# A change to a kernel

A Trainium2 kernel in raw Bass. Each change is traced through the code before it is run; then its result is given, and at the end why.

## The inputs

From the reference program:

~~~python
kernel_name = 'mk_decoder_preln_d1_seqx_r4_0f9587'
~~~

The reference program's inputs, by name, type and shape:

~~~text
x: float32 [4, 512, 512]
ctx_512: float32 [4, 512, 128]
L0_attn_wq_w: float32 [512, 512]
L0_attn_wq_b: float32 [512]
L0_attn_wk_w: float32 [512, 128]
L0_attn_wk_b: float32 [128]
L0_attn_wv_w: float32 [512, 128]
L0_attn_wv_b: float32 [128]
L0_attn_o_w: float32 [512, 512]
L0_attn_o_b: float32 [512]
L0_xattn_W: float32 [1, 256]
L0_xattn_b: float32 [1]
L0_ffn_gate_w: float32 [8, 512]
L0_ffn_w1: float32 [8, 512, 704]
L0_ffn_w2: float32 [8, 352, 512]
L0_ffn_sw1: float32 [352, 512]
L0_ffn_sw2: float32 [352, 512]
L0_ffn_sw3: float32 [512, 352]
~~~

## The kernel

This version passes the check below. Parts that the changes do not touch are left out, as marked.

~~~python
from contextlib import ExitStack
import concourse.bass as bass
from concourse import mybir
F32 = mybir.dt.float32
F16 = mybir.dt.float16
BF16 = mybir.dt.bfloat16
I32 = mybir.dt.int32
U32 = mybir.dt.uint32
ALU = mybir.AluOpType
ACT = mybir.ActivationFunctionType
AX = mybir.AxisListType
B, T, D = 4, 512, 512
P = 128
NT = T // P
KC = D // P
HEADS, KVH, DK = 16, 4, 32
REP = HEADS // KVH
CTX = 128
NE, FF = 8, 352
TOK = B * T
TT = TOK // P
RT = (2 * TOK + NE * (P - 1)) // P
# ... lines 23 to 27 left out
WSCALE = 256.0
# ... lines 29 to 34 left out
SLAB = 3
# ... lines 36 to 51 left out
    def __init__(self, eng, sem, base=0):
        self.eng, self.sem, self.base, self.n = eng, sem, base, 0
    def link(self, ins, carrier=None):
# ... lines 55 to 60 left out
def decoder_kernel(nc, x, ctx, wq, wk, wv, bqk, bv, wo, bo, wi, wj, b_x, gate, w1, w2, cosT, sinT,
                   out, h3d, xsd, x3d, disp, yd):
# ... lines 63 to 66 left out
    with ExitStack() as stack:
# ... lines 68 to 71 left out
        W = sb("W", [P, (NE + 1) * WN], F16)
        ident = sb("ident", [P, P], F32)
        stage = sb("stage", [P, W1N + W2N], F32)
        arena = sb("arena", [P, ARENA], F32)
        used = {"w": SLAB * WN // 2, "a": 0}
        Wf = W[:, :].bitcast(F32)
        def take(where, n):
            o = used[where]
            used[where] = o + n
            assert used[where] <= ((NE + 1) * WN // 2 if where == "w" else ARENA), (where, used)
            return (Wf if where == "w" else arena)[:, o:o + n]
# ... lines 83 to 88 stand in the diff
        xlo = xparts[:, KC * T // 2:].bitcast(F16).rearrange("p (k t) -> p k t", k=KC)
        oT_hi, oT_lo = xhi, xlo
        wqkv_hi = take16("w", KC * NQKV).rearrange("p (k n) -> p k n", k=KC)
        wqkv_lo = take16("w", KC * NQKV).rearrange("p (k n) -> p k n", k=KC)
        wo_hi = take16("w", KC * D).rearrange("p (k n) -> p k n", k=KC)
        wo_lo = take16("w", KC * D).rearrange("p (k n) -> p k n", k=KC)
        pT = take("w", 4 * 2 * T).rearrange("p (s h q) -> p s h q", s=4, h=2)
        cos_sb = take("w", T)
        sin_sb = take("w", T)
        th = take("w", NT * T).rearrange("p (t m) -> p t m", t=NT)
        wo_stage = th
        Qst = take16("w", HEADS * T).rearrange("p (h t) -> p h t", h=HEADS)
        qk_hi = take16("w", 5 * T).rearrange("p (c t) -> p c t", c=5)
        qk_lo = take16("w", 5 * T).rearrange("p (c t) -> p c t", c=5)
        ctx_sb = take("w", NT * CTX).rearrange("p (t d) -> p t d", t=NT)
        ctxT = take("w", T)
        bo_sb = take("w", D)
        bv_sb = take("w", P)
        wj_sb = take("w", P)
        V = take("w", NT * P).rearrange("p (t d) -> p t d", t=NT)
        ones32 = take("w", DK)
        mk = take("w", P // 2).bitcast(BF16)
        identb = take("w", P // 2).bitcast(BF16)
# ... lines 112 to 127 stand in the diff
        qb = take("a", 2 * T).rearrange("p (s t) -> p s t", s=2)
        t1 = take("a", 2 * T).rearrange("p (s t) -> p s t", s=2)
        sh = take("a", T)
        rot = take("a", T)
        recip = rot
        Vn = sh.rearrange("p (t d) -> p t d", t=NT)
        zero = take("a", D)
        nm_hi = take16("a", T)
        nm_lo = take16("a", T)
        ps = stack.enter_context(nc.psum_tensor("ps", [P, 8, 512], F32))
# ... lines 138 to 151 left out
        st_out = sem("st_out")
# ... lines 153 to 165 left out
        sj_ps = sem("sj_ps")
# ... lines 167 to 180 left out
        xrb_ok = sem("xrb_ok")
        op_ps = sem("op_ps")
        x2_ok = sem("x2_ok")
        x3_ok = sem("x3_ok")
        h3_ok = sem("h3_ok")
        whi_ok = sem("whi_ok")
        wlo_ok = sem("wlo_ok")
        row_in = [sem(f"row_in{i}") for i in range(B)]
# ... lines 189 to 199 left out
        blo_ok = sem("blo_ok")
# ... lines 201 to 209 left out
        lg_ok = sem("lg_ok")
        g_in = sem("g_in")
        g_ok = sem("g_ok")
        bconst = sem("bconst")
# ... lines 214 to 232 left out
        table_ok = sem("table_ok")
        ub = {"o": 0}
        def takeb(n):
            o = ub["o"]
            ub["o"] = o + n
# ... lines 238 to 265 stand in the diff
        idx_f = takeb(2 * TT).rearrange("p (c t) -> p c t", c=2)
        w12 = takeb(2 * TT).rearrange("p (c t) -> p c t", c=2)
        slot_f = takeb(2 * TT).rearrange("p (c t) -> p c t", c=2)
        slot_i = takeb(2 * TT).bitcast(I32).rearrange("p (c t) -> p c t", c=2)
        zs = takeb(4 * TT).rearrange("p (c t) -> p c t", c=4)
# ... lines 271 to 279 stand in the diff
        ge = Wf[:, fb0 + 4 * D:fb0 + 8 * D].rearrange("p (s c d) -> p s c d", s=2, c=2)
        fin = stage[:, 4 * D:6 * D].rearrange("p (s d) -> p s d", s=2)
        xs = stage[:, 6 * D:8 * D].rearrange("p (s d) -> p s d", s=2)
        def static(v):
            return isinstance(v, int)
        def w_cols(off, o, n, rows_=P):
            return W[0:rows_, off + o:off + o + n] if static(off) else W[0:rows_, bass.ds(off + o, n)]
        def dram_rows(t_, base, n=P):
            return t_[base:base + n, :] if static(base) else t_[bass.ds(base, n), :]
        def pipeline(eng, base, n, step):
            loops = max(0, (n - 6) // 2) if n > ST else 0
            first = 4 if loops else 0
            for i in range(first):
                step(i, (i + base) % 2, i // 2)
            if loops:
                with eng.Fori(0, loops) as j:
                    step(j * 2 + 4, 0, j + 2)
                    step(j * 2 + 5, 1, j + 2)
            for i in range(first + 2 * loops, n + 2):
                step(i, (i + base) % 2, i // 2)
        def batches(eng, stage_fn):
            stage_fn(0)
            with eng.Fori(1, B - 2) as b:
                stage_fn(b)
            stage_fn(B - 2)
            stage_fn(B - 1)
# ... lines 306 to 312 stand in the diff
        def _(sp):
            def load_x(b):
                sp.wait_ge(xt_ok, b * NT)
                sp.dma_start(xb, dram_rows(x_rows, b * T, T).rearrange("(t p) d -> p t d", p=P)).then_inc(x_in, 16)
            def load_ctx(b):
                sp.wait_ge(ctxT_ps, b)
                sp.dma_start(ctx_sb, dram_rows(ctx_rows, b * T, T).rearrange("(t p) d -> p t d", p=P))\
# ... lines 320 to 337 left out
            def load_xr(b):
                sp.wait_ge(st_out, 16 * 2 * NT * b)
                sp.dma_start(xr, dram_rows(x_rows, b * T, T).rearrange("(t p) d -> p t d", p=P)).then_inc(xr_in, 16)
            def store_rows(b):
                for t in range(NT):
                    sp.wait_ge(x3_ok, NT * b + t + 1)
                    sp.dma_start(dram_rows(x3d, b * T + t * P), x2[:, t, :]).then_inc(st_out, 16)
                for t in range(NT):
                    sp.wait_ge(h3_ok, NT * b + t + 1)
                    sp.dma_start(dram_rows(h3d, b * T + t * P), xr[:, t, :]).then_inc(st_out, 16)
            load_x(0)
            for lo, n, src in ((0, D, wq), (D, P, wk), (D + P, P, wv)):
                sp.dma_start(wstage[:, :, lo:lo + n], src.rearrange("(k p) n -> p k n", p=P)).then_inc(wqkv_in, 16)
            for dst, src in ((bqk_sb[:, 0:5], bqk), (cos_sb, cosT), (sin_sb, sinT), (bv_sb, bv), (wj_sb, wj),
                             (wi_sb[:, 0:1], wi), (bx_sb[:, 0:1], b_x), (bo_sb, bo)):
# ... lines 353 to 358 left out
            with sp.Fori(0, RT) as i:
                sp.dma_start(disp[bass.ds(i * P, P), :], zero).then_inc(zeroed, 16)
            def batch(b):
                load_negmax(b)
                if has(b, 2):
                    load_x(b + 2)
                if has(b, -1):
                    store_rows(b - 1)
                load_xr(b)
                if has(b, 1):
# ... lines 369 to 381 stand in the diff
                src, src0 = (disp, 0) if mode == "routed" else (h3d, first * P)
                dst, dst0 = {"shared": (xsd, 0), "routed": (yd, 0), "final": (out_rows, first * P)}[mode]
                def load(i, slot):
                    if not (static(i) and i + fb < 2):
                        sp.wait_ge(bt_ps, i + (base - 1))
                    sp.dma_start(bx[:, slot, :], dram_rows(src, i * P + src0)).then_inc(b_in[slot], 16)
                def step(i, k, h):
                    if not static(i) or i + 2 < n:
                        load(i + 2, k)
                    if not static(i) or i >= 2:
                        sp.wait_ge(y_ok, i + (fb - 1))
                        sp.dma_start(dram_rows(dst, i * P + (dst0 - 2 * P)), yb[:, k, :]).then_inc(y_out[k], 16)
                        if mode == "final":
# ... lines 395 to 397 left out
                    if mode != "routed" and i < n:
                        sp.dma_start(x3b[:, i % 2, :], x3d[(first + i) * P:(first + i + 1) * P, :])\
                            .then_inc(x3_in[i % 2], 16)
                    if mode == "final" and i < n:
                        sp.dma_start(xs[:, i % 2, :], xsd[i * P:(i + 1) * P, :]).then_inc(xs_in[i % 2], 16)
                    if mode == "shared":
# ... lines 404 to 420 stand in the diff
            sp.wait_ge(sc_out[1], 32 * (TT - first_rows))
            tiles(TT + ST, RT, "routed")
            for k in range(2):
                sp.wait_ge(y_out[k], 16 * (ST // 2))
            tiles(TT + ST + RT, ST, "final")
            for k in range(2):
                sp.wait_ge(y_out[k], 16 * ((TT + RT + 1 - k) // 2))
                sp.wait_ge(fin_out[k], 16 * (ST // 2))
        @block.gpsimd
        def _(pool):
            pool.memset(ident[:, :], 0.0).then_inc(pz, 1)
# ... lines 432 to 435 left out
            pool.affine_select(out=ident[:, :], in_=ident[:, :], compare_op=ALU.not_equal, fill=1.0, base=0,
# ... lines 437 to 440 left out
            pool.tensor_copy(identb, ident[:, :]).then_inc(consts_ok, 1)
            def rope_cos(b):
                for k in range(5):
                    pool.wait_ge(qb_ok, 5 * b + k + 1)
                    pool.wait_ge(rope_ok, 5 * b + max(0, k - 1))
                    pool.tensor_tensor(t1[:, k % 2, :], qb[:, k % 2, :], cos_sb, ALU.mult).then_inc(t1_ok, 1)
            def add_bias(b):
                pool.wait_ge(xr_in, 16 * b + 16)
                for t in range(NT):
                    pool.tensor_tensor(xr[:, t, :], xr[:, t, :], bo_sb, ALU.add).then_inc(xrb_ok, 1)
# ... lines 451 to 456 left out
            def load_expert(s):
                for h in range(2):
                    if not (static(s) and s == 0):
                        pool.wait_ge(wlo_ok, s * 2 + (h - 1))
                    src = (w1, w2)[h]
                    src = src[s:s + 1] if static(s) else src[bass.ds(s, 1)]
# ... lines 463 to 478 left out
            pool.wait_ge(st_out, 16 * 2 * NT * B)
# ... lines 480 to 482 left out
            pool.affine_select(out=lt_b, in_=lt_b, compare_op=ALU.is_gt, fill=0.0, base=0,
                               pattern=[[1, P]], channel_multiplier=-1).then_inc(bconst, 1)
            for dst, pattern in ((iota8, [[0, TT], [1, NE]]), (it128, [[0, NE], [P, 16]]), (itile, [[1, RT], [0, NE]])):
                pool.iota(dst, pattern=pattern, base=0, channel_multiplier=0,
                          allow_small_or_imprecise_dtypes=True).then_inc(bconst, 1)
# ... lines 488 to 493 stand in the diff
            for k in range(2):
                pool.wait_ge(y_out[k], 16 * ((ST + RT + 1 - k) // 2))
            pool.wait_ge(dn_ps, ST + RT)
            for t in range(ST):
                if t >= 2:
                    pool.wait_ge(fin_ok, t - 1)
                    pool.wait_ge(y_ok, ST + RT + t - 1)
                for c in range(2):
                    pool.indirect_dma_start(gd[:, t % 2, c, :], None, yd[:, :],
                                            bass.IndirectOffsetOnAxis(ap=slot_i[:, c, ST + t:ST + t + 1], axis=0))\
                        .then_inc(gd_in[t % 2], 16)
                for c in range(2):
                    pool.indirect_dma_start(ge[:, t % 2, c, :], None, yd[:, :],
                                            bass.IndirectOffsetOnAxis(ap=slot_i[:, c, t:t + 1], axis=0))\
                        .then_inc(ge_in[t % 2], 16)
        @block.scalar
        def _(a):
            def project(b):
                a.wait_ge(proj_ok, 7 * b)
                for t in range(NT):
                    a.wait_ge(xt_ok, NT * b + t + 1)
                    a.activation(xhi[:, :, t * P:(t + 1) * P],
                                 ps[:, XT_BANK[t], :].rearrange("p (k t) -> p k t", k=KC), ACT.Copy).then_inc(xhi_ok, 1)
                if static(b) and b == 0:
                    a.wait_ge(par_in, 16 * NPAR)
                for k in range(5):
                    a.wait_ge(proj_ok, 7 * b + k + 1)
                    a.wait_ge(rope_ok, 5 * b + max(0, k - 1))
                    a.activation(qb[:, k % 2, :], ps[:, PROJ_BANK[k], :], ACT.Identity,
                                 bias=bqk_sb[:, CHUNK[k]:CHUNK[k] + 1], scale=1.0 / WSCALE).then_inc(qb_ok, 1)
            def context(b):
                a.wait_ge(ctxT_ps, b + 1)
                a.activation(ctxT, ps[:, 4, :], ACT.Copy).then_inc(ctxT_ok, 1)
                a.wait_ge(sj_ps, b + 1)
                a.wait_ge(sib_ok, b + 1)
                a.wait_ge(x3_ok, NT * b)
                if static(b) and b == 0:
                    a.wait_ge(wo_ok, 1)
                for t in range(NT):
                    a.activation(th[:, t, :], ps[:, 4, :], ACT.Tanh, bias=sib[:, t:t + 1], scale=0.5).then_inc(th_ok, 1)
# ... lines 534 to 549 left out
            def high_part(s, half):
                o, dst, n, _ = halves[half]
                if static(s) and s > SLAB:
                    a.wait_ge(stage_sp[half], (s - SLAB) * 16)
                    if s >= NE - 1:
                        a.wait_ge(sc_out[0], 32 * first_rows)
                    if s == NE:
                        a.wait_ge(sc_out[1], 32 * (TT - first_rows))
                else:
                    a.wait_ge(stage_in[half], s * 16 + 16)
                a.activation(w_cols(s * WN, dst, n), stage[:, o:o + n], ACT.Copy, scale=WSCALE).then_inc(whi_ok, 1)
            a.wait_ge(wqkv_in, 48)
            a.activation(wqkv_hi[:, :, 0:D], wstage[:, :, 0:D], ACT.Copy, scale=WSCALE)
            a.activation(wqkv_hi[:, :, D:NQKV], wstage[:, :, D:NQKV], ACT.Copy, scale=WSCALE).then_inc(wqkv_hi_ok, 1)
# ... lines 564 to 570 left out
            a.activation(wo_hi, wo_stage, ACT.Copy, scale=WSCALE).then_inc(wo_hi_ok, 1)
            def batch(b):
# ... lines 573 to 576 left out
                context(b)
                if has(b, 1):
                    copy_values(b + 1)
                    for half in range(2):
                        high_part(b, half)
            batches(a, batch)
            def router():
                def step(i, k):
                    a.wait_ge(bt_ps, i + 1)
                    if not static(i) or i >= 2:
                        a.wait_ge(lg_ps, i - 1)
                    a.activation(bhi[:, k, :, :], ps[:, 6 * k, :].rearrange("p (k t) -> p k t", k=KC), ACT.Copy)\
# ... lines 589 to 596 stand in the diff
            def tiles(base, n, mode):
                fb = base - TT
                def hi_part(i, k):
                    a.wait_ge(bt_ps, i + (base + 1))
                    if static(i) and i + fb < 2:
                        a.wait_ge(lg_ps, TT)
                    else:
                        a.wait_ge(up_ps, i + (fb - 1))
                    a.activation(bhi[:, k, :, :], ps[:, 0, :].rearrange("p (k t) -> p k t", k=KC), ACT.Copy)\
                        .then_inc(bhi_ok, 1)
                def step(i, k, h):
                    if not static(i) or i < n:
# ... lines 609 to 611 left out
                        a.activation(sil[:, k, :], ps[:, 1 + 2 * k, 0:FF], ACT.Silu, scale=1.0 / WSCALE)\
# ... lines 613 to 615 left out
                    if not static(i) or 1 <= i <= n:
                        a.wait_ge(at_ps, i + fb)
                        if not static(i) or i + fb >= 3:
                            a.wait_ge(dn_ps, i + (fb - 2))
                        a.activation(ahi[:, 1 - k, :, :], ps[:, 5, 0:3 * P].rearrange("p (k t) -> p k t", k=3), ACT.Copy)\
                            .then_inc(ahi_ok, 1)
                    if mode == "routed" and (not static(i) or i >= 2):
                        a.wait_ge(dn_ps, i + (fb - 1))
                        a.wait_ge(y_out[k], h * 16 + (fb // 2 - 1) * 16)
# ... lines 625 to 639 stand in the diff
        @block.vector
        def _(v):
            def newton(ch, mv_, nw_):
                var, half, tmp, y = (nw_[:, i, :] for i in range(4))
                ch.link(v.tensor_scalar(var, mv_[:, :, 1], EPS, None, ALU.add))
                ch.link(v.tensor_scalar(tmp.bitcast(I32), var.bitcast(I32), 1, None, ALU.arith_shift_right))
                ch.link(v.tensor_scalar(half, var, -0.5, None, ALU.mult))
                ch.link(v.tensor_scalar(y.bitcast(I32), tmp.bitcast(I32), -1, MAGIC, ALU.mult, ALU.add))
                for _ in range(3):
                    ch.link(v.tensor_tensor(tmp, y, y, ALU.mult))
                    ch.link(v.tensor_tensor(tmp, tmp, half, ALU.mult))
                    ch.link(v.scalar_tensor_tensor(out=y, in0=tmp, scalar=1.5, in1=y, op0=ALU.add, op1=ALU.mult))
# ... lines 652 to 660 left out
            def x_stats(b, ch):
                v.wait_ge(x_in, 16 * b + 16)
                norm_stats(ch, xb, stats, mv)
            def x_divide():
                for t in range(NT):
                    v.tensor_scalar(xb[:, t, :], xb[:, t, :], mv[:, t, 0:1], nw[:, 3, t:t + 1], ALU.subtract,
                                    ALU.mult).then_inc(xn_ok, 1)
# ... lines 668 to 699 left out
            def values(b):
                for half in range(2):
                    v.wait_ge(proj_ok, 7 * b + 6 + half)
# ... lines 703 to 707 left out
            def maxima(b):
# ... lines 709 to 717 left out
                v.scalar_tensor_tensor(out=nm_lo[0:HEADS, :], in0=ps[0:HEADS, 5, :], scalar=-1.0,
                                       in1=nm_hi[0:HEADS, :], op0=ALU.mult, op1=ALU.subtract).then_inc(nmlo_ok, 1)
            def normalise(b, c):
                v.wait_ge(pv_ok, PAIRS * b + (8 * c + 8))
                v.wait_ge(oTp_ok, KVH * b + c)
                rc0 = 2 * c + 1
                v.reciprocal(recip, ps[:, GROUP_BANK[c] + 1, :]).then_inc(rc_ok, 1)
                v.wait_ge(rc_ok, b * (2 * KVH) + rc0)
                v.tensor_tensor(recip, ps[:, GROUP_BANK[c], :], recip, ALU.mult).then_inc(oT_ok, 1)
                v.wait_ge(oT_ok, KVH * b + (c + 1))
                v.tensor_copy(oT_hi[:, c, :], recip).then_inc(rc_ok, 1)
                v.wait_ge(rc_ok, b * (2 * KVH) + (rc0 + 1))
                v.tensor_tensor(oT_lo[:, c, :], recip, oT_hi[:, c, :], ALU.subtract).then_inc(oTp_ok, 1)
            def context(b):
                v.wait_ge(si_ps, b + 1)
                v.wait_ge(th_ok, NT * b)
                v.tensor_scalar(sib, ps[:, 5, 0:NT], bx_sb[:, 0:1], 0.5, ALU.add, ALU.mult).then_inc(sib_ok, 1)
            def add_output(b, t):
                if t == 0:
                    v.wait_ge(st_out, 16 * 2 * NT * b)
                v.wait_ge(op_ps, NT * b + (t + 1))
                v.wait_ge(xrb_ok, NT * b + (t + 1))
                v.scalar_tensor_tensor(out=x2[:, t, :], in0=ps[:, OUT_BANK[t], :], scalar=1.0 / WSCALE,
                                       in1=xr[:, t, :], op0=ALU.mult, op1=ALU.add).then_inc(x2_ok, 1)
            def after_chain(b):
                return Chain(v, ch_op, b * N_AFTER)
            def x2_stats(b, ch):
                v.wait_ge(x2_ok, NT * b + NT)
                norm_stats(ch, x2, stats2, mv2)
                newton(ch, mv2, nw2)
                ch.link(v.tensor_tensor(lnB, mv2[:, :, 0], nw2[:, 3, :], ALU.mult))
                v.tensor_scalar(lnA, nw2[:, 3, :], 0.4, 1.0, ALU.mult, ALU.add)
                ch.link(v.tensor_scalar(lnB, lnB, -0.4, 0.3, ALU.mult, ALU.add))
            def form_x3(b, ch):
                v.wait_ge(th_ok, NT * b + NT)
                for t in range(NT):
                    ch.link(v.tensor_scalar(x2[:, t, :], x2[:, t, :], lnA[:, t:t + 1], lnB[:, t:t + 1], ALU.mult,
                                            ALU.add))
                    v.scalar_tensor_tensor(out=x2[:, t, :], in0=th[:, t, :], scalar=0.3, in1=x2[:, t, :],
                                           op0=ALU.mult, op1=ALU.add).then_inc(x3_ok, 1)
            def x3_stats(b, ch):
                v.wait_ge(x3_ok, NT * b + NT)
                norm_stats(ch, x2, stats2, mv2)
                newton(ch, mv2, nw2)
            def form_h3(b, ch):
                for t in range(NT):
                    v.tensor_scalar(xr[:, t, :], x2[:, t, :], mv2[:, t, 0:1], nw2[:, 3, t:t + 1], ALU.subtract,
                                    ALU.mult).then_inc(h3_ok, 1)
                assert ch.n == N_AFTER, ch.n
            def low_part(s, half):
                o, dst, n, _ = halves[half]
                v.wait_ge(whi_ok, s * 2 + (half + 1))
                v.scalar_tensor_tensor(out=w_cols(s * WN, dst + n, n), in0=stage[:, o:o + n], scalar=WSCALE,
                                       in1=w_cols(s * WN, dst, n), op0=ALU.mult, op1=ALU.subtract).then_inc(wlo_ok, 1)
# ... lines 772 to 775 left out
            v.scalar_tensor_tensor(out=wqkv_lo.rearrange("p k n -> p (k n)"), in0=stage[:, 0:KC * NQKV], scalar=WSCALE,
                                   in1=wqkv_hi.rearrange("p k n -> p (k n)"), op0=ALU.mult,
# ... lines 778 to 783 left out
            v.scalar_tensor_tensor(out=wo_lo, in0=wo_stage, scalar=WSCALE, in1=wo_hi, op0=ALU.mult,
                                   op1=ALU.subtract).then_inc(wo_ok, 1)
            def batch(b):
# ... lines 787 to 791 left out
                ch = after_chain(b - 1) if has(b, -1) else None
                if ch:
                    x2_stats(b - 1, ch)
                normalise(b, 0)
                if ch:
                    form_x3(b - 1, ch)
                normalise(b, 1)
                if ch:
# ... lines 800 to 810 stand in the diff
                if has(b, 1):
                    low_part(b, 0)
                add_output(b, 1)
                if has(b, 1):
                    low_part(b, 1)
                add_output(b, 2)
                if has(b, 2):
# ... lines 818 to 855 stand in the diff
                for t in range(TT):
                    ins = v.max(srt[:, t, :], LG[:, t, :])
                rch.link(ins)
                for t in range(TT):
                    ins = v.max_index(sidx[:, t, :], srt[:, t, :], LG[:, t, :])
                rch.link(ins)
                v.tensor_tensor(EX, srt, srt[:, :, 0:1].to_broadcast([P, TT, NE]), ALU.subtract).then_inc(diff_ok, 1)
                for c in range(2):
                    rch.link(v.tensor_copy(idx_f[:, c, :], sidx[:, :, c]))
                for c, one_hot in ((0, M1), (1, M2)):
                    rch.link(v.tensor_tensor(one_hot, iota8, idx_f[:, c, :].unsqueeze(2).to_broadcast([P, TT, NE]),
                                             ALU.is_equal))
                v.tensor_tensor(Mb, M1.rearrange("p t e -> p (t e)"), M2.rearrange("p t e -> p (t e)"), ALU.add)\
                    .then_inc(mb_ok, 1)
            def count_pairs():
                v.wait_ge(cnt_ps, 1)
                tot = ps[:, 7, TT * NE:2 * TT * NE].rearrange("p (t e) -> p t e", t=TT)
                rch.link(v.memset(pre[:, 0, :], 0.0))
                for t in range(1, TT):
                    rch.link(v.tensor_tensor(pre[:, t, :], tot[:, t - 1, :], pre[:, t - 1, :], ALU.add))
                rch.link(v.tensor_tensor(nte[:, 0, :], tot[:, TT - 1, :], pre[:, TT - 1, :], ALU.add))
                rch.link(v.tensor_tensor(cmp, it128, nte[:, 0, :].unsqueeze(2).to_broadcast([P, NE, 16]), ALU.is_lt))
                rch.link(v.tensor_reduce(nte[:, 1, :], cmp, AX.X, ALU.add))
# ... lines 879 to 881 left out
            def place_pairs():
# ... lines 883 to 885 left out
                v.tensor_scalar(toff[:, 0:RT], toff_f[:, 0:RT], float(WN), None, ALU.add).then_inc(table_ok, 1)
# ... lines 887 to 893 left out
                v.tensor_copy(slot_i, slot_f).then_inc(route_ok, 1)
# ... lines 895 to 905 left out
            def tiles(base, n, mode):
                fb = base - TT
                def lo_part(i, k):
                    v.wait_ge(bhi_ok, i + (base + 1))
                    v.tensor_tensor(blo[:, k, :, :], ps[:, 0, :].rearrange("p (k t) -> p k t", k=KC), bhi[:, k, :, :],
                                    ALU.subtract).then_inc(blo_ok, 1)
# ... lines 912 to 922 left out
                def step(i, k, h):
                    if not static(i) or i < n:
# ... lines 925 to 927 left out
                        v.scalar_tensor_tensor(out=act[:, k, :], in0=ps[:, 2 + 2 * k, 0:FF], scalar=1.0 / WSCALE,
                                               in1=sil[:, k, :], op0=ALU.mult, op1=ALU.mult).then_inc(act_ok, 1)
                    if not static(i) or i + 1 < n:
                        lo_part(i + 1, 1 - k)
                    if not static(i) or 1 <= i <= n:
                        v.wait_ge(ahi_ok, i + fb)
                        v.tensor_tensor(alo[:, 1 - k, :, :], ps[:, 5, 0:3 * P].rearrange("p (k t) -> p k t", k=3),
                                        ahi[:, 1 - k, :, :], ALU.subtract).then_inc(alo_ok, 1)
                    if mode == "final" and i >= 2:
# ... lines 937 to 946 left out
                        add_rows(x3b[:, s, :], gd, ST + i - 2, s).then_inc(x3g_ok, 1)
                        v.wait_ge(x3g_ok, i - 1)
                    if mode != "routed" and i >= 2:
                        s, seen = i % 2, i // 2
                        v.wait_ge(dn_ps, i + (fb - 1))
                        v.wait_ge(x3_in[s], 16 * seen + (16 * (ST // 2) if mode == "final" else 0))
                        if i + fb >= 4:
                            v.wait_ge(y_out[k], 16 * ((i - 2 + fb) // 2))
                        v.scalar_tensor_tensor(out=yb[:, k, :], in0=ps[:, 6, :], scalar=1.0 / WSCALE, in1=x3b[:, s, :],
                                               op0=ALU.mult, op1=ALU.add).then_inc(y_ok, 1)
                    if mode == "shared":
                        if i == 0:
                            place_pairs()
# ... lines 960 to 972 stand in the diff
        @block.tensor
        def _(pe):
            def project(b):
                for t in range(NT):
                    pe.wait_ge(xn_ok, NT * b + (t + 1))
                    if t < 2:
                        pe.wait_ge(v_ok, 2 * b)
                    for k in range(KC):
                        ins = pe.transpose(ps[:, XT_BANK[t], k * P:(k + 1) * P], xb[:, t, k * P:(k + 1) * P], ident[:, :])
# ... lines 982 to 987 left out
                for k, c in enumerate(CHUNK):
# ... lines 989 to 991 left out
                    for wpart, xpart in terms:
# ... lines 993 to 996 left out
                        for kc in range(KC):
                            ins = pe.matmul(ps[:, PROJ_BANK[k], :], wpart[:, kc, c * P:(c + 1) * P], xpart[:, kc, :],
                                            start=(n == 0), stop=(n == 3 * KC - 1))
                            n += 1
                    ins.then_inc(proj_ok, 1)
                for half in range(2):
                    pe.wait_ge(qb_ok, 5 * b + (4 + half))
# ... lines 1004 to 1011 left out
            def context(b):
                pe.wait_ge(ctx_ld, 16 * b + 16)
                pe.wait_ge(oT_ok, KVH * b + 3)
                for t in range(NT):
                    ins = pe.transpose(ps[:, 4, t * P:(t + 1) * P], ctx_sb[:, t, :], ident[:, :])
                ins.then_inc(ctxT_ps, 1)
                pe.wait_ge(ctxT_ok, b + 1)
                for t in range(NT):
                    ins = pe.matmul(ps[:, 5, t:t + 1], ctxT[:, t * P:(t + 1) * P], wi_sb[:, 0:1], start=True, stop=True)
                ins.then_inc(si_ps, 1)
                pe.matmul(ps[:, 4, :], wj_sb, ctxT, start=True, stop=True).then_inc(sj_ps, 1)
            def row_scores(b):
                pe.wait_ge(kst_in, 16 * 3 * KVH * b + 16 * 3 * KVH)
                pe.wait_ge(qst_in, 16 * 3 * REP * b + 16 * 3 * REP)
                for u in range(PAIRS):
# ... lines 1027 to 1029 left out
                    elif u == 2:
                        pe.wait_ge(x2_ok, NT * b)
# ... lines 1032 to 1043 left out
                pe.wait_ge(x2_ok, NT * b)
# ... lines 1045 to 1083 left out
            def output(b):
# ... lines 1085 to 1088 left out
                for t in range(NT):
                    if t >= 2:
                        pe.wait_ge(x2_ok, NT * b + (t - 1))
                    n = 0
                    for opart, wpart in ((oT_hi, wo_hi), (oT_hi, wo_lo), (oT_lo, wo_hi)):
                        for c in range(KC):
                            ins = pe.matmul(ps[:, OUT_BANK[t], :], opart[:, c, t * P:(t + 1) * P], wpart[:, c, :],
                                            start=(n == 0), stop=(n == 3 * KC - 1))
# ... lines 1097 to 1102 left out
            def batch(b):
                row_scores(b)
                if has(b, 1):
                    project(b + 1)
                attend(b)
                context(b)
                output(b)
# ... lines 1110 to 1120 stand in the diff
                    if i >= 2:
                        pe.wait_ge(lg_ok, i - 1)
                    n = 0
                    for left, g in ((bhi, g_hi), (bhi, g_lo), (blo, g_hi)):
                        for c in range(KC):
                            ins = pe.matmul(ps[:, 7 - 2 * k, 0:NE], left[:, k, c, :], g[:, c, :], start=(n == 0),
                                            stop=(n == 3 * KC - 1))
                            n += 1
                    ins.then_inc(lg_ps, 1)
                for i in range(TT + 1):
                    if i < TT:
                        transpose_rows(i, i % 2)
                    if i >= 1:
                        logits(i - 1, (i - 1) % 2)
            def tiles(base, n, mode):
                fb = base - TT
                def transpose_rows(i, k, h):
                    pe.wait_ge(b_in[k], 16 * ((i + fb) // 2 + 1) if static(i) else h * 16 + (fb // 2 + 1) * 16)
                    pe.wait_ge(blo_ok, i + base)
                    for c in range(KC):
                        ins = pe.transpose(ps[:, 0, c * P:(c + 1) * P], bx[:, k, c * P:(c + 1) * P], ident[:, :])
                    ins.then_inc(bt_ps, 1)
                def expert_of(i):
                    if mode != "routed":
                        return 0
                    at = toff[0:1, i:i + 1] if static(i) else toff[0:1, bass.ds(i, 1)]
# ... lines 1147 to 1161 left out
                def down(i, k):
# ... lines 1163 to 1166 left out
                    for left, part in ((ahi, 0), (ahi, 1), (alo, 0)):
                        for c, (_, r) in enumerate(FCH):
                            ins = pe.matmul(ps[:, 6, :], left[0:r, k, c, :],
                                            w_cols(off, 2 * W1N + part * W2N + c * D, D, r), start=(n == 0), stop=(n == 8))
                            n += 1
                    ins.then_inc(dn_ps, 1)
                def step(i, k, h):
# ... lines 1174 to 1177 left out
                    if not static(i) or 1 <= i <= n:
# ... lines 1179 to 1181 left out
                        for c, (o, r) in enumerate(FCH):
                            ins = pe.transpose(ps[0:r, 5, c * P:(c + 1) * P], act[:, 1 - k, o:o + r], ident[:, :])
                        ins.then_inc(at_ps, 1)
                    if not static(i) or i >= 2:
                        down(i - 2, k)
                transpose_rows(0, base % 2, 0)
                if mode == "shared":
                    pe.wait_ge(mb_ok, 1)
                    pe.wait_ge(lg_ok, TT)
# ... lines 1191 to 1196 stand in the diff
            tiles(TT, ST, "shared")
            pe.wait_ge(wlo_ok, 2 * (NE + 1))
            pe.wait_ge(table_ok, 1)
            pe.wait_ge(route_ok, 1)
            tiles(TT + ST, RT, "routed")
            tiles(TT + ST + RT, ST, "final")
def rope_tables():
    import numpy as np
    half = DK // 2
    inv = (1.0 / 10000.0 ** (np.arange(half, dtype=np.float32) / np.float32(half))).astype(np.float32)
    ang = np.arange(T, dtype=np.float32)[None, :] * inv[:, None]
# ... lines 1208 to 1210 left out
def kernel(**inputs):
# ... lines 1212 to 1219 left out
    w1 = np.concatenate([np.concatenate([g["L0_ffn_sw1"].T, g["L0_ffn_sw2"].T], axis=1)[None], g["L0_ffn_w1"]])
    w2 = np.concatenate([g["L0_ffn_sw3"].T[None], g["L0_ffn_w2"]])
    w2 = np.concatenate([w2, np.zeros((NE + 1, len(FCH) * P - FF, D), np.float32)], axis=1)
    ins = {
        "x": g["x"], "ctx": g["ctx_512"], "wq": g["L0_attn_wq_w"], "wk": g["L0_attn_wk_w"], "wv": g["L0_attn_wv_w"],
        "bqk": np.concatenate([g["L0_attn_wq_b"], g["L0_attn_wk_b"]]).reshape(5, P).T,
        "bv": np.broadcast_to(g["L0_attn_wv_b"], (P, P)),
        "wo": g["L0_attn_o_w"], "bo": np.broadcast_to(g["L0_attn_o_b"], (P, D)),
        "wi": W12[0, :CTX].reshape(CTX, 1), "wj": np.broadcast_to(W12[0, CTX:].reshape(CTX, 1), (CTX, P)),
# ... lines 1229 to 1242 left out
~~~

## The check

Each version is built for the chip and then run in the instruction-level simulator with its race detector on. The run must end, and the outputs must be finite and agree with the reference within bounds. A version can fail by a data race, a semaphore race, a deadlock, NaN or inf, wrong values, a read of memory that it has not written, or a refusal by the build. The simulator fills memory that was never written with NaN and refuses most reads of bytes that still belong to an earlier tile.

## Change 1, to the kernel above

~~~diff
--- before.py
+++ after.py
@@ -83,6 +83,16 @@
         def take16(where, n):
             return take(where, n // 2).bitcast(F16)
         wstage = stage[:, 0:KC * NQKV].rearrange("p (k n) -> p k n", k=KC)
+        stats = take("w", NT * 6).rearrange("p (t s) -> p t s", t=NT)
+        mv = take("w", NT * 2).rearrange("p (t s) -> p t s", t=NT)
+        stats2 = take("w", NT * 6).rearrange("p (t s) -> p t s", t=NT)
+        mv2 = take("w", NT * 2).rearrange("p (t s) -> p t s", t=NT)
+        nw = take("w", 16).rearrange("p (k t) -> p k t", k=4)
+        nw2 = take("w", 16).rearrange("p (k t) -> p k t", k=4)
+        sib = take("w", 4)
+        lnA = take("w", 4)
+        lnB = take("w", 4)
+        bx_sb = take("w", 2)
         xb = take("w", NT * D).rearrange("p (t d) -> p t d", t=NT)
         xparts = take("w", KC * T)
         xhi = xparts[:, 0:KC * T // 2].bitcast(F16).rearrange("p (k t) -> p k t", k=KC)
@@ -112,16 +122,6 @@
         m = take("w", NT * HEADS).rearrange("p (t h) -> p t h", t=NT)
         bqk_sb = take("w", 6)
         wi_sb = take("w", 2)
-        bx_sb = take("w", 2)
-        stats = take("w", NT * 6).rearrange("p (t s) -> p t s", t=NT)
-        mv = take("w", NT * 2).rearrange("p (t s) -> p t s", t=NT)
-        stats2 = take("w", NT * 6).rearrange("p (t s) -> p t s", t=NT)
-        mv2 = take("w", NT * 2).rearrange("p (t s) -> p t s", t=NT)
-        nw = take("w", 16).rearrange("p (k t) -> p k t", k=4)
-        nw2 = take("w", 16).rearrange("p (k t) -> p k t", k=4)
-        sib = take("w", 4)
-        lnA = take("w", 4)
-        lnB = take("w", 4)
         x2 = take("a", NT * D).rearrange("p (t d) -> p t d", t=NT)
         xr = take("a", NT * D).rearrange("p (t d) -> p t d", t=NT)
         Kst = take16("a", KVH * T).rearrange("p (c t) -> p c t", c=KVH)
@@ -238,28 +238,33 @@
             assert ub["o"] <= ARENA, ub["o"]
             return arena[:, o:o + n]
         bx = takeb(2 * D).rearrange("p (s d) -> p s d", s=2)
+        yb = takeb(2 * D).rearrange("p (s d) -> p s d", s=2)
+        x3b = takeb(2 * D).rearrange("p (s d) -> p s d", s=2)
+        it128 = takeb(NE * 16).rearrange("p (e k) -> p e k", e=NE)
+        cmp = takeb(NE * 16).rearrange("p (e k) -> p e k", e=NE)
+        itile = takeb(RT * NE).rearrange("p (i e) -> p i e", i=RT)
+        pre = takeb(TT * NE).rearrange("p (t e) -> p t e", t=TT)
+        M1 = takeb(TT * NE).rearrange("p (t e) -> p t e", t=TT)
+        M2 = takeb(TT * NE).rearrange("p (t e) -> p t e", t=TT)
+        assert ub["o"] <= 2 * NT * D
+        ub["o"] = 2 * NT * D
         bhi = takeb(D).bitcast(F16).rearrange("p (s k t) -> p s k t", s=2, k=KC)
         blo = takeb(D).bitcast(F16).rearrange("p (s k t) -> p s k t", s=2, k=KC)
-        sil = takeb(2 * FF).rearrange("p (s f) -> p s f", s=2)
-        act = takeb(2 * FF).rearrange("p (s f) -> p s f", s=2)
-        ahi = takeb(3 * P).bitcast(F16).rearrange("p (s k t) -> p s k t", s=2, k=3)
-        alo = takeb(3 * P).bitcast(F16).rearrange("p (s k t) -> p s k t", s=2, k=3)
-        yb = takeb(2 * D).rearrange("p (s d) -> p s d", s=2)
-        x3b = takeb(2 * D).rearrange("p (s d) -> p s d", s=2)
         lsr = takeb(3 * TT * NE)
         LG = lsr[:, 0:TT * NE].rearrange("p (t e) -> p t e", t=TT)
         sidx = lsr[:, TT * NE:2 * TT * NE].bitcast(U32).rearrange("p (t e) -> p t e", t=TT)
         R = lsr[:, 2 * TT * NE:].rearrange("p (t e) -> p t e", t=TT)
         cmt = lsr[:, 0:RT * NE].rearrange("p (i e) -> p i e", i=RT)
+        EX = takeb(TT * NE).rearrange("p (t e) -> p t e", t=TT)
+        g_f = EX[:, 0:KC, :]
+        g_hi = takeb(KC * NE // 2).bitcast(F16).rearrange("p (k e) -> p k e", k=KC)
+        g_lo = takeb(KC * NE // 2).bitcast(F16).rearrange("p (k e) -> p k e", k=KC)
+        sil = takeb(2 * FF).rearrange("p (s f) -> p s f", s=2)
+        act = takeb(2 * FF).rearrange("p (s f) -> p s f", s=2)
+        ahi = takeb(3 * P).bitcast(F16).rearrange("p (s k t) -> p s k t", s=2, k=3)
+        alo = takeb(3 * P).bitcast(F16).rearrange("p (s k t) -> p s k t", s=2, k=3)
         srt = takeb(TT * 8).rearrange("p (t e) -> p t e", t=TT)
-        EX = takeb(TT * NE).rearrange("p (t e) -> p t e", t=TT)
-        M1 = takeb(TT * NE).rearrange("p (t e) -> p t e", t=TT)
-        M2 = takeb(TT * NE).rearrange("p (t e) -> p t e", t=TT)
-        pre = takeb(TT * NE).rearrange("p (t e) -> p t e", t=TT)
         iota8 = takeb(TT * NE).rearrange("p (t e) -> p t e", t=TT)
-        it128 = takeb(NE * 16).rearrange("p (e k) -> p e k", e=NE)
-        cmp = takeb(NE * 16).rearrange("p (e k) -> p e k", e=NE)
-        itile = takeb(RT * NE).rearrange("p (i e) -> p i e", i=RT)
         Mb = takeb(TT * NE // 2).bitcast(BF16)
         lt_b = takeb(P // 2).bitcast(BF16)
         on_b = takeb(P // 2).bitcast(BF16)
@@ -271,9 +276,6 @@
         nte = takeb(4 * NE).rearrange("p (c e) -> p c e", c=4)
         toff_f = takeb(RT + 1)
         toff = takeb(RT + 1).bitcast(I32)
-        g_hi = takeb(KC * NE // 2).bitcast(F16).rearrange("p (k e) -> p k e", k=KC)
-        g_lo = takeb(KC * NE // 2).bitcast(F16).rearrange("p (k e) -> p k e", k=KC)
-        g_f = EX[:, 0:KC, :]
         rows16 = Wf[:, (NE - 1) * WN // 2:(NE - 1) * WN // 2 + TT * D].rearrange("p (t d) -> p t d", t=TT)
         fb0 = WN // 2
         gd = Wf[:, fb0:fb0 + 4 * D].rearrange("p (s c d) -> p s c d", s=2, c=2)
@@ -306,7 +308,7 @@
         def has(b, ahead):
             return not static(b) or 0 <= b + ahead < B
         first_rows = -(-(WN // 2) // D)
-        units_at = ((), (0,), (1,), (2, 3), (4, 5), (6,), (7,), (8,), (9,), ())
+        units_at = ((), (0, 1), (2,), (3, 4), (5,), (6, 7), (8,), (9,), (10,), (11,))
         halves = ((0, 0, W1N, 2 * FF), (W1N, 2 * W1N, W2N, D))
         block = stack.enter_context(nc.Block())
         @block.sync
@@ -369,13 +371,18 @@
                     load_stacks(b + 1)
                     load_ctx(b + 1)
             batches(sp, batch)
+            sp.wait_ge(sj_ps, B)
+            sp.wait_ge(xrb_ok, NT * B)
+            sp.dma_start(g_f, gate.rearrange("(k p) e -> p k e", p=P)).then_inc(g_in, 16)
+            def load_rows(b):
+                sp.dma_start(rows16[:, b * NT:(b + 1) * NT, :],
+                             h3d[b * T:(b + 1) * T, :].rearrange("(t p) d -> p t d", p=P)).then_inc(row_in[b], 16)
+            for b in range(B - 1):
+                load_rows(b)
             store_rows(B - 1)
             sp.wait_ge(zeroed, 16 * RT)
             sp.wait_ge(st_out, 16 * 2 * NT * B)
-            sp.dma_start(g_f, gate.rearrange("(k p) e -> p k e", p=P)).then_inc(g_in, 16)
-            for b in range(B):
-                sp.dma_start(rows16[:, b * NT:(b + 1) * NT, :],
-                             h3d[b * T:(b + 1) * T, :].rearrange("(t p) d -> p t d", p=P)).then_inc(row_in[b], 16)
+            load_rows(B - 1)
             def tiles(base, n, mode):
                 fb = base - TT
                 first = 0 if mode == "shared" else ST
@@ -404,17 +411,14 @@
                         for u in units_at[i]:
                             load_half(2 + u)
                 def load_half(u):
-                    if u < 2 * (NE + 1 - SLAB) - 2:
-                        sp.wait_ge(wlo_ok, 2 * SLAB + u + 1)
-                        s, half = SLAB + 1 + u // 2, u % 2
+                    if u < 2 * (NE + 1 - SLAB):
+                        sp.wait_ge(wlo_ok, 2 * SLAB + u - 1)
+                        s, half = SLAB + u // 2, u % 2
                         o, _, cols, r = halves[half]
                         sp.dma_start(stage[:, o:o + cols].rearrange("p (k n) -> p k n", n=r),
                                      (w1, w2)[half][s].rearrange("(k p) n -> p k n", p=P)).then_inc(stage_sp[half], 16)
                 for i in range(2):
                     load(i, (i + base) % 2)
-                if mode == "shared":
-                    for u in range(2):
-                        load_half(u)
                 pipeline(sp, base, n, step)
             tiles(TT, ST, "shared")
             sp.wait_ge(sc_out[0], 32 * first_rows)
@@ -488,6 +492,8 @@
             pool.wait_ge(zeroed, 16 * RT)
             pool.wait_ge(route_ok, 1)
             for t in range(TT):
+                if t % NT == 0:
+                    pool.wait_ge(row_in[t // NT], 16)
                 for c in range(2):
                     pool.indirect_dma_start(disp[:, :], bass.IndirectOffsetOnAxis(ap=slot_i[:, c, t:t + 1], axis=0),
                                             rows16[:, t, :], None).then_inc(sc_out[int(t >= first_rows)], 16)
@@ -589,8 +595,6 @@
                         .then_inc(bhi_ok, 1)
                 step(0, 0)
                 step(1, 1)
-                for half in range(2):
-                    high_part(SLAB, half)
                 with a.Fori(1, TT // 2) as j:
                     step(j * 2, 0)
                     step(j * 2 + 1, 1)
@@ -625,15 +629,14 @@
                         a.activation(yb[:, k, :], ps[:, 6, :], ACT.Copy, scale=1.0 / WSCALE).then_inc(y_ok, 1)
                     if mode == "shared":
                         for u in units_at[i]:
-                            high_part(SLAB + 1 + u // 2, u % 2)
+                            high_part(SLAB + u // 2, u % 2)
                         if i == 2:
                             a.wait_ge(diff_ok, 1)
                             a.activation(EX, EX, ACT.Exp).then_inc(e_ok, 1)
                 hi_part(0, base % 2)
                 pipeline(a, base, n, step)
-            a.wait_ge(h3_ok, NT * B)
+            router()
             a.wait_ge(st_out, 16 * 2 * NT * B)
-            router()
             tiles(TT, ST, "shared")
             tiles(TT + ST, RT, "routed")
             tiles(TT + ST + RT, ST, "final")
@@ -800,11 +803,11 @@
                     x3_stats(b - 1, ch)
                     form_h3(b - 1, ch)
                 normalise(b, 2)
+                normalise(b, 3)
+                context(b)
                 if has(b, 2):
                     xch = x_chain(b + 2)
                     x_stats(b + 2, xch)
-                normalise(b, 3)
-                context(b)
                 if has(b, 2):
                     newton(xch, mv, nw)
                 add_output(b, 0)
@@ -818,38 +821,35 @@
                     x_divide()
                 add_output(b, 3)
             batches(v, batch)
-            ch = after_chain(B - 1)
-            x2_stats(B - 1, ch)
-            form_x3(B - 1, ch)
-            x3_stats(B - 1, ch)
-            form_h3(B - 1, ch)
-            v.wait_ge(st_out, 16 * 2 * NT * B)
             rch = Chain(v, r_dve)
             v.wait_ge(g_in, 16)
             rch.link(v.tensor_scalar(g_f, g_f, WSCALE, None, ALU.mult))
             v.memset(ps[96:P, 5, 2 * P:3 * P], 0.0).then_inc(g_ok, 1)
             rch.link(v.tensor_copy(g_hi, g_f))
             v.tensor_tensor(g_lo, g_f, g_hi, ALU.subtract).then_inc(g_ok, 1)
-            def router():
+            def route_tiles(first, last):
                 def lo_part(i, k):
                     v.wait_ge(bhi_ok, i + 1)
                     v.tensor_tensor(blo[:, k, :, :], ps[:, 6 * k, :].rearrange("p (k t) -> p k t", k=KC), bhi[:, k, :, :],
                                     ALU.subtract).then_inc(blo_ok, 1)
                 def take_logits(i, k):
                     v.wait_ge(lg_ps, i + 1)
-                    row = LG[:, i, :] if static(i) else LG[:, bass.ds(i, 1), :].rearrange("p o e -> p (o e)")
-                    v.tensor_scalar(row, ps[:, 7 - 2 * k, 0:NE], 1.0 / WSCALE, None, ALU.mult).then_inc(lg_ok, 1)
-                lo_part(0, 0)
-                lo_part(1, 1)
-                take_logits(0, 0)
-                for half in range(2):
-                    low_part(SLAB, half)
-                with v.Fori(1, TT // 2) as j:
-                    lo_part(j * 2, 0)
-                    take_logits(j * 2 - 1, 1)
-                    lo_part(j * 2 + 1, 1)
-                    take_logits(j * 2, 0)
-                take_logits(TT - 1, 1)
+                    v.tensor_scalar(LG[:, i, :], ps[:, 7 - 2 * k, 0:NE], 1.0 / WSCALE, None, ALU.mult).then_inc(lg_ok, 1)
+                for i in range(first, last):
+                    lo_part(i, i % 2)
+                    if i >= 1:
+                        take_logits(i - 1, (i - 1) % 2)
+                if last == TT:
+                    take_logits(TT - 1, 1)
+            ch = after_chain(B - 1)
+            route_tiles(0, NT)
+            x2_stats(B - 1, ch)
+            route_tiles(NT, 2 * NT)
+            form_x3(B - 1, ch)
+            route_tiles(2 * NT, 3 * NT)
+            x3_stats(B - 1, ch)
+            form_h3(B - 1, ch)
+            route_tiles(3 * NT, TT)
             def best_two():
                 v.wait_ge(bconst, 5)
                 v.wait_ge(lg_ok, TT)
@@ -960,13 +960,13 @@
                         if i == 2:
                             weigh_pairs()
                         for u in units_at[i]:
-                            low_part(SLAB + 1 + u // 2, u % 2)
+                            low_part(SLAB + u // 2, u % 2)
                 lo_part(0, base % 2)
                 if mode == "shared":
                     best_two()
                     count_pairs()
                 pipeline(v, base, n, step)
-            router()
+            v.wait_ge(st_out, 16 * 2 * NT * B)
             tiles(TT, ST, "shared")
             tiles(TT + ST, RT, "routed")
             tiles(TT + ST + RT, ST, "final")
@@ -1110,11 +1110,16 @@
             batches(pe, batch)
             def router():
                 def transpose_rows(i, k):
-                    pe.wait_ge(row_in[i // NT], 16)
+                    own = i >= (B - 1) * NT
+                    if own:
+                        pe.wait_ge(h3_ok, i + 1)
+                    else:
+                        pe.wait_ge(row_in[i // NT], 16)
                     if i >= 2:
                         pe.wait_ge(blo_ok, i - 1)
                     for c in range(KC):
-                        ins = pe.transpose(ps[:, 6 * k, c * P:(c + 1) * P], rows16[:, i, c * P:(c + 1) * P], ident[:, :])
+                        row = (xr[:, i % NT, :] if own else rows16[:, i, :])[:, c * P:(c + 1) * P]
+                        ins = pe.transpose(ps[:, 6 * k, c * P:(c + 1) * P], row, ident[:, :])
                     ins.then_inc(bt_ps, 1)
                 def logits(i, k):
                     pe.wait_ge(blo_ok, i + 1)
@@ -1191,6 +1196,7 @@
                     pe.matmul(ps[:, 7, 0:TT * NE], lt_b, Mb, start=True, stop=True)
                     pe.matmul(ps[:, 7, TT * NE:2 * TT * NE], on_b, Mb, start=True, stop=True).then_inc(cnt_ps, 1)
                 pipeline(pe, base, n, step)
+            pe.wait_ge(x2_ok, NT * B)
             pe.wait_ge(g_ok, 2)
             router()
             pe.wait_ge(wlo_ok, 2)
~~~

### Trace

1. Hunks in order.
- w takes: stats, mv, stats2, mv2, nw, nw2, sib, lnA, lnB, bx_sb move from the end of the "w" area to its front.
- `takeb` order: yb, x3b, it128, cmp, itile, pre, M1, M2 move into the first 2·NT·D words of arena. EX, g_hi, g_lo, sil, act, ahi, alo move too.
- `units_at`: 12 units.
- sp: the gate load and `load_rows` for batches 0-2 are issued before `store_rows(B - 1)`; batch 3 comes after the waits on `zeroed` and `st_out`.
- `load_half`: index and wait shifted by two; the two initial calls are gone.
- pool: waits on `row_in` before scatters.
- scalar: `high_part(SLAB)` moves from the router into the shared tiles; the router runs before the `st_out` wait.
- vector: `x_stats` placed later in a batch; `router` becomes `route_tiles` interleaved with the last batch's tail; the `st_out` wait moves after it.
- tensor: router rows of the last batch come from `xr` on `h3_ok`; a wait on `x2_ok` is added.

2. Layout of "w" in fp32 words. W1N = 2816, W2N = 1536, WN = 8704 follow from the halves (KC·2·FF, 3·512, both parts). Start is 3·4352 = 13056. The small tiles take 110, to 13166. Then xb 15214, xparts 17262, wqkv 20334, wo 22382, pT 26478, cos and sin 27502, th 29550, Qst 33646, qk_hi 34926, qk_lo 36206, ctx_sb 36718, ctxT 37230, bo_sb 37742. rows16 starts at 7·4352 = 30464; batches 0-2 fill up to 36608. Can that overwrite live data of batch 3? It covers part of Qst, qk_hi, qk_lo and part of ctx_sb. `sp.wait_ge(sj_ps, B)` follows the tensor queue's matmul in context(3), which comes after row_scores and the ctx transposes. The Trainium skill's TensorE page says matmuls complete in program order, so those reads are over. stats2, lnA, th and x2 lie outside the range. Closed.

3. Is h3d for batches 0-2 stored before the early loads? `load_xr(3)` on the same sequencer waits `st_out` at 16·2·NT·3, all the stores of batches 0-2. Closed by that wait.

4. Arena, attention side, fp32 words: x2 0-2048, xr 2048-4096, Kst 4096-5120, qb 5120-6144, t1 to 7168, sh to 7680, rot to 8192, zero 8192-8704.
Routing side after the change: bx 0-1024, yb to 2048, x3b to 3072, it128 to 3200, cmp to 3328, itile (RT = 39, 312 words) to 3640, pre to 3768, M1 to 3896, M2 to 4024. The assert against 4096 holds. From 4096: bhi 4608, blo 5120, lsr 5504, EX 5632, g_hi and g_lo 5664, sil 6368, act 7072, ahi 7456, alo 7840, srt 7968, iota8 8096, Mb 8160, lt_b 8224, on_b 8288.

5. Early router buffers: bhi and blo lie on Kst, LG and g_f on qb. Kst's last reader is attend(3) on the tensor queue, ahead of every router `bt_ps`, and bhi waits for `bt_ps`. Closed.

6. Does the interleaving block? Vector runs tiles 0-3, x2_stats, 4-7, form_x3, 8-11, x3_stats and form_h3, then 12-15. Row 11's last need is `row_in[2]`, loaded before `store_rows(B - 1)` blocks. route_tiles(8, 12) ends with take_logits(10); the tensor queue issues logits(10) after transpose 11, before transpose 12, which waits `h3_ok` 13. Row 12 needs form_h3, which needs nothing from tile 12. No cycle.

7. Weight loads: the shared steps call `load_half(2 + u)` for u = 0..11, so 2..13, with 12 and 13 cut by `u < 12`. u = 2 waits `wlo_ok` 7: the first half of expert 3 is split, so its stage half is free, and s = 4. u = 11 gives s = 8, half 1. high_part and low_part cover units 0..11 as experts 3..8, so `wlo_ok` reaches 18, the value tensor waits for. Expert 3's stage comes through `stage_in`, as high_part's else branch says. Closed.

8. Now the pool constants. Pool passes `pool.wait_ge(st_out, 16 * 2 * NT * B)` and later writes `for dst, pattern in ((iota8, ...), (it128, ...), (itile, ...))`. it128 is 3072-3200 and itile 3328-3640. Per row, xr[:, 2, :] is 3072-3584 and xr[:, 3, :] is 3584-4096. Who still reads them? The h3 store DMAs are finished at full `st_out`. But the new line `row = (xr[:, i % NT, :] if own else rows16[:, i, :])` makes the tensor queue read xr for i = 12..15. Row 14 is xr[:, 2, :], row 15 is xr[:, 3, :].

9. Question: does anything hold the iotas until transposes 14 and 15 are done? Transpose 14 waits `h3_ok` 15 and `blo_ok` 13; transpose 15 waits `h3_ok` 16 and `blo_ok` 14. Pool's `st_out` count depends on `x3_ok` and `h3_ok` through sp's stores, never on `bt_ps`, `bhi_ok` or `blo_ok`. form_h3 issues all four rows before route_tiles(12, 16) begins, so the stores can complete while the tensor queue is still at row 12 or 13. No printed wait in pool names a router semaphore at that point. Scalar and vector hold their `st_out` waits in their own queues, which does not order pool against tensor. The write of it128 and the read of xr[:, 2, :] are unordered. Lines 480-482 are left out; they are unchanged, and before the change these constants sat at 7424-7552 and 7680-7992, away from xr.

10. The other new overlap: lt_b 8160-8224 and on_b 8224-8288 lie on zero 8192-8704, which 39 sp DMAs read with `.then_inc(zeroed, 16)`. Pool's wait on `zeroed` is printed only after the constants, and sp's `zeroed` wait comes after `store_rows(B - 1)`, so `st_out` does not carry it. Sharing a queue does not help: the DMA page of the Trainium skill denies completion order between DMAs on one queue. This is a second unordered pair, though in time the zeroing is likely finished long before. Previously on_b ended at 8184, below zero.

11. Vector's writes on zero (idx_f and later) are ordered: they follow lo_part(0) of the shared tiles, which rests on `b_in`, which sp issues after `zeroed`. x3b loads over xr[:, 0:2, :] follow `bt_ps` 17, past the whole router. Both close.

12. Ranking: the constants over zero and the constants over xr are both missing orders on every schedule. The xr pair is also close in time, and may put iota values into the logits of rows in batch 3, but the race detector would report before values are compared. The forecast is a data race in SBUF between pool's constants and the reads of xr or zero.

Verdict before the run: it fails with a data race (chance of passing: 7 in 100).

### Result

The version failed with a data race.

~~~text
RaceCondition: Single-core race (core 0)
WRITE(arena) without proper synchronization with prior op READ(arena) which is PE instruction #2233, but this WRITE is only synchronized with PE instructions through #2200.
Prior Instruction I-6804 :  PE Matmult wait:S[blo_ok]>=13 out=[dt.float32@ps_set:[[4096, 128], [1, 128]]] in=[dt.float32@ident_set:[[128, 128], [1, 128]], dt.float32@arena_set+3072:[[9552, 128], [1, 128]]] start_tensor_calc=True stop_tensor_calc=True is_transpose=True tile_size=(128, 128) tile_position=(0, 0) 
Current Instruction I-907 :  PL Iota out=[dt.float32@arena_set+3072:[[9552, 128], [1, 128]]] pattern=[[0, 8], [128, 16]] base=0 channel_multiplier=0  update:S[bconst]++1
~~~

## Trying a fix

Steps 8 and 9 found it: I-907 is pool's iota into it128 at 3072; I-6804, waiting for `blo_ok` 13, is transpose 14 reading `xr[:, 2, :]`. Pool needs `bt_ps` at TT. Step 10's constants over `zero` need `zeroed`; both waits belong before them.

~~~diff
--- before.py
+++ after.py
@@ -482,4 +482,6 @@
             batches(pool, batch)
             pool.wait_ge(st_out, 16 * 2 * NT * B)
+            pool.wait_ge(bt_ps, TT)
+            pool.wait_ge(zeroed, 16 * RT)
             pool.memset(lt_b, 1.0).then_inc(pz, 1)
             pool.memset(on_b, 1.0).then_inc(bconst, 1)
~~~

The sixteenth `bt_ps` follows every router transpose, and full `zeroed` covers all 39 reads of `zero`. Neither depends on pool's constants: `best_two` needs `bconst` only after vector's router tiles, so no cycle appears. Later `bt_ps` increments follow on the same tensor queue. No space changes. The main risk is a second race in the new layout, hidden so far, perhaps involving left-out lines. Chance of passing: 82 in 100.

The patched version passed the check.

The pass confirms the `bt_ps` wait against the reported race; nothing was run on a chip. "Step 10's constants over `zero` need `zeroed`" is false: full `st_out` already covers those reads, so that wait is more order than needed, and no run tested it alone. Pool's constants can no longer overlap transposes 12 to 15, though the early router and its rows from `xr` stay.

## Why change 1 failed

The rule is the message's: a write must be synchronized with the prior read. Pool's `st_out` wait reaches furthest into the tensor queue through vector, as far as `logits(10)`. Before the change the tables lay at 7424-7552 and 7680-7992, and the transposes read `rows16`. A chip would be exposed too: the Trainium skill's architecture page calls unsynced concurrent access a real hazard. No run shows wrong values there.

The trace in hindsight. The forecast of a data race was right; steps 8 and 9 decided it. Step 9, "never on `bt_ps`, `bhi_ok` or `blo_ok`": false. `form_h3` follows `route_tiles(2 * NT, 3 * NT)`, so `st_out` carries `bhi_ok` 12 and `lg_ps` 11; that still leaves row 14 open. Step 10, "Sharing a queue does not help": false for this pair. Within one ring a later write comes after an earlier read, and the zeroing DMAs read `zero`; they and the later stores span 128 partitions, hence all 16 engines. Step 12, "both missing orders on every schedule": true of `xr` only.

To carry over. When a change makes an engine read a buffer later than before, or lays another buffer over its words, list every buffer aliased onto those words and trace each writer's wait back to the exact instruction of the reading engine that it covers.
